# A change to a kernel

A Trainium2 kernel in Tile for eight cores. Each change is traced through the code before it is run; then its result is given, and at the end why.

## The reference

~~~python
import numpy as np
import jax
import jax.numpy as jnp
def _softmax(x, axis=-1):
    return jax.nn.softmax(x, axis=axis)
def _gelu(x):
    return jax.nn.gelu(x, approximate=True)
def _silu(x):
    return jax.nn.silu(x)
def _sigmoid(x):
    return jax.nn.sigmoid(x)
def _layernorm(x, axis=-1, eps=1e-05):
    m = jnp.mean(x, axis=axis, keepdims=True)
    v = jnp.var(x, axis=axis, keepdims=True)
    return (x - m) / jnp.sqrt(v + eps)
def _scatter_add(tgt, idx, src, axis=0):
    return tgt.at[idx].add(src)
def _segment_sum(src, seg, n):
    return jax.ops.segment_sum(src, seg, n)
kernel_name = 'mk_rec_standalone_d1_rec_r8_120f6f'
def setup_float32(seed: int=0):
    np.random.seed(seed)
    _w = jnp.asarray
    def _rec_inputs():
        import jax
        import jax.numpy as jnp
        _rk = jax.random.key(0)
        r_x = -0.000611745 + 1.00059 * jax.random.normal(jax.random.fold_in(_rk, 1), (2048, 39, 16), jnp.float32)
        return r_x
    r_x = _rec_inputs()
    def _L0_rec_setup():
        import jax, jax.numpy as jnp
        import numpy as np
        key = jax.random.key(0)
        k1, k2, k3 = jax.random.split(key, 3)
        B, M, D = (512, 39, 16)
        H = [128, 128]
        x = jax.random.normal(k1, (B, M, D), dtype=jnp.float32)
        W0 = jax.random.normal(k2, (1, M * M, H[0]), dtype=jnp.float32) * 0.05
        W1 = jax.random.normal(k3, (1, M * H[0], H[1]), dtype=jnp.float32) * 0.05
        return {'x': x, 'W0': W0, 'W1': W1}
    _L0_rec_all = _L0_rec_setup()
    _L0_rec_in = {k: v for k, v in _L0_rec_all.items() if k in ('W0', 'W1')}
    del _L0_rec_all
    return {'r_x': r_x, 'L0_rec_W0': _L0_rec_in['W0'], 'L0_rec_W1': _L0_rec_in['W1']}
def reference_float32(r_x, L0_rec_W0, L0_rec_W1):
    import jax
    import jax.numpy as jnp
    def _L0_rec_ref(x, W0, W1):
        import jax, jax.numpy as jnp
        import numpy as np
        m = x.shape[1]
        x0 = x
        xk = x
        outs = []
        for W in (W0, W1):
            Hk = xk.shape[1]
            Hn = W.shape[-1]
            Wr = W.reshape(m, Hk, Hn)
            xk = jnp.einsum('bid,bjd,ijh->bhd', x0, xk, Wr)
            outs.append(xk)
        result = jnp.concatenate(outs, axis=1)
        return jnp.sum(result, axis=-1)
    y = _L0_rec_ref(r_x, L0_rec_W0, L0_rec_W1)
    return y
_drawn_inputs = setup_float32
def setup_float32(seed=0):
    import zlib
    import numpy as np
    out = dict(_drawn_inputs(seed))
    spreads = {}
    factors = {}
    for name, (base, spread) in spreads.items():
        noise = np.random.default_rng([zlib.crc32(name.encode()), seed]).standard_normal(out[name].shape)
        drawn = base * np.exp(spread * noise) if base else spread * noise
        out[name] = jnp.asarray(drawn.astype(out[name].dtype))
    for name, factor in factors.items():
        out[name] = (out[name] * factor).astype(out[name].dtype)
    return out
def setup_inputs():
    return {k: jnp.asarray(v).astype(jnp.bfloat16) for k, v in setup_float32(0).items()}
def reference(**inputs):
    out = reference_float32(**{k: v.astype(jnp.float32) for k, v in inputs.items()})
    return jax.tree.map(lambda v: v.astype(jnp.bfloat16), out)
~~~

## The kernel

This version passes the check below.

~~~python
import numpy as np
import ml_dtypes
import concourse.bass as bass
from concourse import mybir
from concourse.replica_groups import get_cc_xor_peer_info
M = 39
SH = [(0, 0, 0), (1, 10, 19), (3, 18, 33), (16, 22, 28), (0, 7, None)]
PAIRS = [(0, 1), (0, 2), (1, 2), (0, 3), (1, 3), (2, 3), (0, 4)]
def input_shard_spec():
    return {"r_x": (("core_a", "core_b", "hbm"), None, None)}
def _consts():
    sel = np.zeros((2, 128, 5, 128), np.float32)
    for v in range(5):
        for k in range(3):
            if SH[v][k] is None:
                continue
            for i in range(M):
                src = (i + SH[v][k]) % M
                sel[0, src, v, k * M + i] = 1
                sel[1, M + src, v, k * M + i] = 1
    e39 = np.zeros((128, M), np.float32)
    for i in range(M):
        e39[i, i] = 1
    ident = np.eye(128, dtype=np.float32)
    mask = np.zeros((128, 2), np.float32)
    for p in range(128):
        mask[p, (p // 16) % 2] = 1
    blob = np.concatenate([sel[0, :, 0:2].reshape(128, 256), sel[1, :, 0:2].reshape(128, 256), sel[0, :, 2:5].reshape(128, 384), sel[1, :, 2:5].reshape(128, 384), e39, ident, np.zeros((128, 1), np.float32)], axis=1)
    idx = np.zeros((117, 14), np.uint32)
    for t, (u, v) in enumerate(PAIRS):
        for k in range(3):
            for i in range(M):
                if SH[v][k] is None or SH[u][k] is None:
                    continue
                p = (i + SH[u][k]) % M
                q = (i + SH[v][k]) % M
                idx[k * M + i, 2 * t] = p * M + q
                idx[k * M + i, 2 * t + 1] = q * M + p
    return blob.astype(ml_dtypes.bfloat16), idx, mask
def kernel(tc, ins, outs):
    nc = tc.nc
    with tc.manual_schedule():
        _body(tc, nc, ins, outs)
def _body(tc, nc, ins, outs):
    bf = mybir.dt.bfloat16
    f32 = mybir.dt.float32
    x, W0, W1, out = ins["r_x"], ins["L0_rec_W0"], ins["L0_rec_W1"], outs[0]
    blob, idxn, maskn = _consts()
    NB = blob.shape[1]
    cb = nc.inline_tensor(blob, name="cblob")
    ci = nc.inline_tensor(idxn, name="cidx")
    cm = nc.inline_tensor(maskn, name="cmask")
    KR = [117, 117, 117, 117, 117, 117, 78]
    TA = [0, 1, 2, 3, 4, 6, 5]
    TB = [0, 1, 2, 3, 5, 6, 4]
    POOLB = [5, 4]
    HWT = [1, 3, 6]
    A = nc.scalar.copy
    V = nc.vector.tensor_copy
    TT = ("T0", "T1", "T2", "T3")
    LL = ("L0", "L1", "L2", "L3")
    GM = ((0, 6), (6, 11), (11, 16))
    with tc.sbuf_pool(name="sb", bufs=1) as sb, tc.psum_pool(name="ps", bufs=1) as pp, \
            tc.tile_pool(name="dr", bufs=1, space=bass.MemoryType.DRAM) as dr:
        xsA = sb.tile([2 * M, 2, 512], bf, name="xsA")
        xsB = sb.tile([M, 128, 16], bf, name="xsB")
        xd = dr.tile([2 * M, 2048], bf, name="xd")
        cb0 = sb.tile([2 * M, 512], bf, name="cb0")
        cb1 = sb.tile([2 * M, 768], bf, name="cb1")
        cb2 = sb.tile([128, NB - 1280], bf, name="cb2")
        cit = sb.tile([128, 14], mybir.dt.uint32, name="cit")
        cmt = sb.tile([128, 2], f32, name="cmt")
        w0g = [sb.tile([128, 2, 128], bf, name=f"w0g{t}") for t in range(7)]
        w0s = [sb.tile([128, 128], bf, name=f"w0s{t}") for t in range(7)]
        w1 = [sb.tile([128, 13, 128], bf, name=f"w1_{p}") for p in range(3)]
        recv = [sb.tile([128, n, 256], bf, name=f"recv{k}") for k, n in enumerate((8, 3, 4))]
        ot = [sb.tile([128, 256], bf, name=f"ot{h}") for h in range(2)]
        warm = sb.tile([128, 512], bf, name="warm")
        scr = sb.tile([128, 8], bf, name="scr")
        XR = [117, 117, 117, 117, 78]
        XA = [sb.tile([128, 2048], bf, name=f"xA{v}") for v in range(5)]
        XB = [sb.tile([128, 2048], bf, name=f"xB{v}") for v in range(5)]
        Z = [[sb.tile([128, 2048], bf, name=f"z{t}h{h}") for t in range(7)] for h in range(2)]
        x1 = [[sb.tile([128, 4, 128], bf, name=f"x1h{h}k{k}") for k in range(4)] for h in range(2)]
        xb = [sb.tile([128, 16, 2, 40], bf, name=f"xb{h}") for h in range(2)]
        gs = [sb.tile([128, 40, 128], bf, name=f"gs{h}") for h in range(2)]
        def xtile(h, v, m):
            return (XA, XB)[h][v][:, m * 128:(m + 1) * 128]
        def load_xA(n):
            for g in range(2):
                b0 = 64 * n + 32 * g
                nc.sync.dma_start(out=xsA[g * M:(g + 1) * M, n].rearrange("p (b d) -> p b d", d=16), in_=x[b0:b0 + 32, :, :].rearrange("b i d -> i b d"))
        W0v = W0[0]
        def segs(t):
            for k, s in enumerate(SH[PAIRS[t][1]]):
                if s is None:
                    continue
                n = M - s
                if s == 0:
                    nc.sync.dma_start(out=w0g[t][0:M, 0], in_=bass.AP(W0v.tensor, W0v.offset, [[40 * 128, n], [1, 128]]))
                    continue
                nc.sync.dma_start(out=w0g[t][k * M:k * M + n], in_=bass.AP(W0v.tensor, W0v.offset + s * 128, [[40 * 128, n], [38 * s * 128, 2], [1, 128]]))
                if s:
                    nc.sync.dma_start(out=w0g[t][k * M + n:(k + 1) * M], in_=bass.AP(W0v.tensor, W0v.offset + n * 128, [[40 * 128, s], [38 * n * 128, 2], [1, 128]]))
        def xbload(v):
            nk = 3 if v < 4 else 2
            s0 = SH[v][0]
            st = SH[v][1] - SH[v][0]
            a = xd[:]
            nc.sync.dma_start(out=XB[v][0:nk * M], in_=bass.AP(a.tensor, a.offset + s0 * 2048, [[st * 2048, nk], [2048, M], [1, 2048]]))
        nc.sync.dma_start(out=cb0[:], in_=cb[0:2 * M, 0:512])
        load_xA(0)
        nc.sync.dma_start(out=cit[0:117], in_=ci[:, :])
        load_xA(1)
        nc.sync.dma_start(out=cb1[:], in_=cb[0:2 * M, 512:1280])
        nc.sync.dma_start(out=xsB[:], in_=x[128:256, :, :].rearrange("b i d -> i b d"))
        nc.sync.dma_start(out=cmt[:], in_=cm[:, :])
        nc.sync.dma_start(out=cb2[:], in_=cb[:, 1280:NB])
        segs(1)
        for k in range(2):
            nc.sync.dma_start(out=xd[k * M:(k + 1) * M], in_=xsB.rearrange("p b d -> p (b d)"))
        segs(3)
        xbload(0)
        xbload(1)
        segs(6)
        xbload(2)
        xbload(3)
        xbload(4)
        for p in range(3):
            nc.sync.dma_start(out=w1[p][:], in_=W1[0, 13 * 128 * p:13 * 128 * (p + 1)].rearrange("(i j) h -> j i h", j=128))
        nc.vector.memset(warm[:], 0.0)
        nc.gpsimd.memset(w0g[6][0:M, 1], 0.0)
        nc.scalar.copy(scr[:], warm[:, 0:8])
        for t in range(7):
            if t in HWT:
                continue
            for o in range(2):
                nc.gpsimd.indirect_dma_start(
                    out=w0g[t][0:117, o, :], out_offset=None, in_=W0[0],
                    in_offset=bass.IndirectOffsetOnAxis(ap=cit[0:117, 2 * t + o:2 * t + o + 1], axis=0))
        for h in range(2):
            for s in range(2):
                nc.gpsimd.tensor_copy(xb[h][:, :, s, 39:40], cmt[:, s:s + 1].unsqueeze(1).to_broadcast([128, 16, 1]))
        e39 = cb2[:, 0:39]
        ident = cb2[:, 39:167]
        def selw(v, g):
            c = (g * 256 + v * 128) if v < 2 else (g * 384 + (v - 2) * 128)
            return (cb0 if v < 2 else cb1)[:, c:c + 128]
        def bank(tag, nm):
            return pp.tile([128, 512], f32, name=nm, tag=tag)
        def selA(v, c, tag):
            n, g = c // 2, c % 2
            pt = bank(tag, f"psA{v}{c}")
            nc.tensor.matmul(pt[:], lhsT=selw(v, g), rhs=xsA[:, n], start=True, stop=True)
            return XA[v][0:XR[v], c * 512:(c + 1) * 512], pt[0:XR[v]]
        def zmul(h, t, eng, parts=1, which=None):
            u, v = PAIRS[t]
            r = KR[t]
            X = (XA, XB)[h]
            n = 2048 // parts
            for g in (range(parts) if which is None else (which,)):
                c = slice(g * n, (g + 1) * n)
                eng.tensor_mul(Z[h][t][0:r, c], X[u][0:r, c], X[v][0:r, c])
        def w0add(t):
            r = KR[t]
            nc.vector.tensor_add(w0s[t][0:r], w0g[t][0:r, 0], w0g[t][0:r, 1])
        def l1(h, pl, t):
            r = KR[t]
            T = (TA, TB)[h]
            for m in range(16):
                nc.tensor.matmul(pl[m // 4][:, (m % 4) * 128:(m % 4 + 1) * 128], lhsT=Z[h][t][0:r, m * 128:(m + 1) * 128], rhs=w0s[t][0:r],
                                 start=(t == T[0] and m % 4 == 0), stop=(t == T[-1]), skip_group_check=True)
        def x1ev(h, pl, engs):
            for k in range(4):
                engs[k](x1[h][k].rearrange("p a b -> p (a b)"), pl[k][:])
        def xt(h, tags):
            px = [bank(tags[k], f"px{h}{k}") for k in range(2)]
            for m in range(16):
                nc.tensor.matmul(px[m // 8][:, (m % 8) * M:(m % 8 + 1) * M], lhsT=xtile(h, 0, m)[0:117], rhs=e39[0:117], start=True, stop=True)
            for k in range(2):
                for s in range(2):
                    nc.scalar.mul(xb[h][:, 8 * k:8 * k + 8, s, 0:M], px[k][:, 0:312].rearrange("p (m i) -> p m i", i=M), cmt[:, s:s + 1])
        def gpass(h, k, tags, engs):
            m0, m1 = GM[k]
            nm = m1 - m0
            pg = [bank(tags[q], f"pg{h}{k}{q}") for q in range(4)]
            for m in range(m0, m1):
                for q in range(4):
                    nc.tensor.matmul(pg[q][:, (m - m0) * 80:(m - m0 + 1) * 80], lhsT=x1[h][m // 4][32 * q:32 * q + 32, m % 4],
                                     rhs=xb[h][32 * q:32 * q + 32, m].rearrange("p s i -> p (s i)"), start=True, stop=True)
            gv = gs[h].rearrange("p i (m q s) -> p q m s i", q=4, s=2)
            for q in range(4):
                engs[q](gv[:, q, m0:m1], pg[q][:, 0:80 * nm].rearrange("p (m s i) -> p m s i", s=2, i=40))
        def w1mm(po, h, i0, i1):
            for i in range(i0, i1):
                nc.tensor.matmul(po[:, 0:128], lhsT=gs[h][:, i], rhs=w1[i // 13][:, i % 13], start=(i == 0), stop=(i == M - 1))
        def r1mm(h, tag):
            pr = bank(tag, f"pr{h}")
            nc.tensor.matmul(pr[:, 0:128], lhsT=gs[h][:, M], rhs=ident, start=True, stop=True)
            A(ot[h][:, 0:128], pr[:, 0:128])
        pw = bank("L3", "pw")
        def dummy(n):
            for _ in range(n):
                nc.tensor.matmul(pw[:], lhsT=warm[:, 0:128], rhs=warm[:], start=True, stop=True)
        dummy(7)
        ev = {}
        for v, c, tag in ((0, 0, "T0"), (1, 0, "T1"), (0, 1, "T2"), (1, 1, "T3"), (0, 2, "L0"), (1, 2, "L1"), (0, 3, "L2"), (1, 3, "L3")):
            ev[v, c] = selA(v, c, tag)
        for c in range(4):
            A(*ev[0, c])
            (A if c == 2 else V)(*ev[1, c])
            if c == 1:
                zmul(0, 0, nc.vector, 2, 0)
        def sels(f, v, tags):
            es = [f(v, k, tags[k]) for k in range(4)]
            for e in es:
                A(*e)
        sels(selA, 2, TT)
        sels(selA, 3, LL)
        zmul(0, 0, nc.vector, 2, 1)
        w0add(0)
        plA = [bank(t, f"plA{t}") for t in TT]
        l1(0, plA, 0)
        zmul(0, 1, nc.vector, 2)
        w0add(1)
        l1(0, plA, 1)
        sels(selA, 4, LL)
        zmul(0, 2, nc.vector)
        w0add(2)
        l1(0, plA, 2)
        zmul(0, 5, nc.gpsimd)
        zmul(0, 3, nc.vector)
        w0add(3)
        l1(0, plA, 3)
        xt(0, LL[0:2])
        zmul(0, 4, nc.vector)
        w0add(4)
        l1(0, plA, 4)
        zmul(0, 6, nc.vector)
        w0add(6)
        w0add(5)
        l1(0, plA, 6)
        l1(0, plA, 5)
        for t in POOLB:
            zmul(1, t, nc.gpsimd)
        for t in TB:
            if t not in POOLB:
                zmul(1, t, nc.vector)
        x1ev(0, plA, (A, A, A, A))
        plB = [bank(t, f"plB{t}") for t in LL]
        l1(1, plB, TB[0])
        l1(1, plB, TB[1])
        gpass(0, 0, TT, (A, V, A, V))
        l1(1, plB, TB[2])
        l1(1, plB, TB[3])
        gpass(0, 1, TT, (A, V, A, V))
        l1(1, plB, TB[4])
        gpass(0, 2, TT, (A, V, A, V))
        xt(1, TT[2:4])
        l1(1, plB, TB[5])
        l1(1, plB, TB[6])
        x1ev(1, plB, (A, V, A, V))
        poA = bank("L0", "poA")
        gpass(1, 0, TT, (A, V, A, V))
        w1mm(poA, 0, 0, 12)
        gpass(1, 1, ("T0", "L1", "L2", "L3"), (A, V, A, A))
        w1mm(poA, 0, 12, 24)
        gpass(1, 2, ("T1", "T2", "T3", "T0"), (V, A, V, A))
        w1mm(poA, 0, 24, M)
        V(ot[0][:, 128:256], poA[:, 0:128])
        r1mm(0, "L2")
        r1mm(1, "L3")
        poB = bank("L1", "poB")
        w1mm(poB, 1, 0, M)
        A(ot[1][:, 128:256], poB[:, 0:128])
        ov = out[:, :].rearrange("(r h p) f -> h p r f", r=8, h=2)
        SG = {r: (1 if r < 4 else 2) for r in range(1, 8)}
        with tc.collective(replica_groups=[list(range(8))], shared_outs=[r[:] for r in recv], sems=3) as cc:
            for arm in tc.SwitchCoreId([mybir.EngineType.Pool, mybir.EngineType.SP], n=128):
                r = arm.logical % 8
                if r == 0:
                    cc.wait_entry_barrier(synchronizes=[t[:] for t in recv])
                    nc.sync.dma_start(out=ov[0, :, 0], in_=ot[0][:])
                    cc.wait_inc(cc.sems[0], 7 * 8, acquire=[recv[0][:]])
                    nc.sync.dma_start(out=ov[0, :, 1:8], in_=recv[0][:, 1:8])
                    nc.sync.dma_start(out=ov[1, :, 0], in_=ot[1][:])
                    cc.wait_inc(cc.sems[1], 3 * 8, acquire=[recv[1][:]])
                    nc.sync.dma_start(out=ov[1, :, 1:4], in_=recv[1][:, 0:3])
                    cc.wait_inc(cc.sems[2], 4 * 8, acquire=[recv[2][:]])
                    nc.sync.dma_start(out=ov[1, :, 4:8], in_=recv[2][:])
                else:
                    pi = get_cc_xor_peer_info(arm.logical, r, node_id_4=arm.node_id_4)
                    mask, n = 0, 0
                    for bit in range(16):
                        if (pi.peer_dma_mask >> bit) & 1 and n < 8:
                            mask |= 1 << bit
                            n += 1
                    k = SG[r]
                    for h, dst, sem in ((0, recv[0][:, r], cc.sems[0]), (1, recv[k][:, r - 1 if k == 1 else r - 4], cc.sems[k])):
                        cc.remote_dma(dst, ot[h][:], remote_sem=sem, pid=pi.peer_pid, routing_id=pi.peer_routing_id, dma_engine_mask=mask)
~~~

## The check

Each version is built for the chip and then run in the instruction-level simulator with its race detector on. The run must end, and the outputs must be finite and agree with the reference within bounds. A version can fail by a data race, a semaphore race, a deadlock, NaN or inf, wrong values, a read of memory that it has not written, or a refusal by the build. The simulator fills memory that was never written with NaN and refuses most reads of bytes that still belong to an earlier tile. Tile gives a tile its slot at its first write; tiles of one tag take their slots in the order in which the code first writes them, while other ready work may be reordered; a deadlock over slots is found when the kernel is built. The race detector takes semaphore waits and drains, with what follows from them, as order. Queue order serves between TensorE's matmuls and transposes, except in the row-tile case below; on another engine it does not order a compute instruction's write after an earlier compute instruction's read, whatever the distance. It also counts as data races, when nothing orders them, two engines on one PSUM bank and 32-partition quadrant, reads included; two matmuls from different row tiles of one tiling mode into one bank and quadrant; and two Pool instructions in which different Q7 cores both read or both write the same 16 partitions, the cores being counted from each operand's start partition. A wait on an engine's compute instruction covers its earlier compute instructions. Most reads of SBUF or PSUM bytes last written under another tensor's name are refused, padding included.

## Change 1, to the kernel above

~~~diff
--- before.py
+++ after.py
@@ -4,38 +4,42 @@
 from concourse import mybir
 from concourse.replica_groups import get_cc_xor_peer_info
 M = 39
-SH = [(0, 0, 0), (1, 10, 19), (3, 18, 33), (16, 22, 28), (0, 7, None)]
-PAIRS = [(0, 1), (0, 2), (1, 2), (0, 3), (1, 3), (2, 3), (0, 4)]
+SH = [(0, 0, 0), (1, 10, 19), (3, 18, 33), (16, 22, 28)]
+PAIRS = [(0, 1), (0, 2), (1, 2), (0, 3), (1, 3), (2, 3)]
 def input_shard_spec():
     return {"r_x": (("core_a", "core_b", "hbm"), None, None)}
+NX = 11
+EX = [7, 0, 0, None]
+L = M - NX
+U = [list(range(NX, M)) * 2, list(range(NX, M)) + [(i + 7) % M for i in range(NX, M)]]
+def _rows(v):
+    r = [(i + SH[v][k]) % M for k in range(3) for i in range(M)]
+    return r if EX[v] is None else r + list(range(EX[v], EX[v] + NX))
 def _consts():
-    sel = np.zeros((2, 128, 5, 128), np.float32)
-    for v in range(5):
-        for k in range(3):
-            if SH[v][k] is None:
-                continue
-            for i in range(M):
-                src = (i + SH[v][k]) % M
-                sel[0, src, v, k * M + i] = 1
-                sel[1, M + src, v, k * M + i] = 1
+    sel = np.zeros((2, 128, 4, 128), np.float32)
+    for v in range(4):
+        for r, src in enumerate(_rows(v)):
+            sel[0, src, v, r] = 1
+            sel[1, M + src, v, r] = 1
+    selu = np.zeros((128, 2, 128), np.float32)
+    for u in range(2):
+        for g in range(2):
+            for r, src in enumerate(U[u]):
+                selu[g * M + src, u, 64 * g + r] = 1
     e39 = np.zeros((128, M), np.float32)
     for i in range(M):
         e39[i, i] = 1
     ident = np.eye(128, dtype=np.float32)
-    mask = np.zeros((128, 2), np.float32)
+    mask = np.zeros((128, 3), np.float32)
     for p in range(128):
         mask[p, (p // 16) % 2] = 1
-    blob = np.concatenate([sel[0, :, 0:2].reshape(128, 256), sel[1, :, 0:2].reshape(128, 256), sel[0, :, 2:5].reshape(128, 384), sel[1, :, 2:5].reshape(128, 384), e39, ident, np.zeros((128, 1), np.float32)], axis=1)
-    idx = np.zeros((117, 14), np.uint32)
-    for t, (u, v) in enumerate(PAIRS):
-        for k in range(3):
-            for i in range(M):
-                if SH[v][k] is None or SH[u][k] is None:
-                    continue
-                p = (i + SH[u][k]) % M
-                q = (i + SH[v][k]) % M
-                idx[k * M + i, 2 * t] = p * M + q
-                idx[k * M + i, 2 * t + 1] = q * M + p
+        mask[p, 2] = 1 if p < 3 * M else 0
+    blob = np.concatenate([sel[0, :, 0:2].reshape(128, 256), sel[1, :, 0:2].reshape(128, 256), sel[0, :, 2:4].reshape(128, 256), sel[1, :, 2:4].reshape(128, 256), selu.reshape(128, 256), e39, ident, np.zeros((128, 1), np.float32)], axis=1)
+    idx = np.zeros((128, 14), np.uint32)
+    for t, (u, v) in enumerate(PAIRS[:6]):
+        for r, (p, q) in enumerate(zip(_rows(u), _rows(v))):
+            idx[r, 2 * t] = p * M + q
+            idx[r, 2 * t + 1] = q * M + p
     return blob.astype(ml_dtypes.bfloat16), idx, mask
 def kernel(tc, ins, outs):
     nc = tc.nc
@@ -50,7 +54,7 @@
     cb = nc.inline_tensor(blob, name="cblob")
     ci = nc.inline_tensor(idxn, name="cidx")
     cm = nc.inline_tensor(maskn, name="cmask")
-    KR = [117, 117, 117, 117, 117, 117, 78]
+    KR = [128, 117, 128, 117, 117, 117]
     TA = [0, 1, 2, 3, 4, 6, 5]
     TB = [0, 1, 2, 3, 5, 6, 4]
     POOLB = [5, 4]
@@ -69,7 +73,7 @@
         cb1 = sb.tile([2 * M, 768], bf, name="cb1")
         cb2 = sb.tile([128, NB - 1280], bf, name="cb2")
         cit = sb.tile([128, 14], mybir.dt.uint32, name="cit")
-        cmt = sb.tile([128, 2], f32, name="cmt")
+        cmt = sb.tile([128, 3], f32, name="cmt")
         w0g = [sb.tile([128, 2, 128], bf, name=f"w0g{t}") for t in range(7)]
         w0s = [sb.tile([128, 128], bf, name=f"w0s{t}") for t in range(7)]
         w1 = [sb.tile([128, 13, 128], bf, name=f"w1_{p}") for p in range(3)]
@@ -77,10 +81,11 @@
         ot = [sb.tile([128, 256], bf, name=f"ot{h}") for h in range(2)]
         warm = sb.tile([128, 512], bf, name="warm")
         scr = sb.tile([128, 8], bf, name="scr")
-        XR = [117, 117, 117, 117, 78]
-        XA = [sb.tile([128, 2048], bf, name=f"xA{v}") for v in range(5)]
-        XB = [sb.tile([128, 2048], bf, name=f"xB{v}") for v in range(5)]
-        Z = [[sb.tile([128, 2048], bf, name=f"z{t}h{h}") for t in range(7)] for h in range(2)]
+        XR = [128, 128, 128, 117]
+        XA = [sb.tile([128, 2048], bf, name=f"xA{v}") for v in range(4)]
+        XB = [sb.tile([128, 2048], bf, name=f"xB{v}") for v in range(4)]
+        XU = [[sb.tile([128, 1024], bf, name=f"xu{u}h{h}") for u in range(2)] for h in range(2)]
+        Z = [[sb.tile([128, 2048 if t < 6 else 1024], bf, name=f"z{t}h{h}") for t in range(7)] for h in range(2)]
         x1 = [[sb.tile([128, 4, 128], bf, name=f"x1h{h}k{k}") for k in range(4)] for h in range(2)]
         xb = [sb.tile([128, 16, 2, 40], bf, name=f"xb{h}") for h in range(2)]
         gs = [sb.tile([128, 40, 128], bf, name=f"gs{h}") for h in range(2)]
@@ -93,24 +98,29 @@
         W0v = W0[0]
         def segs(t):
             for k, s in enumerate(SH[PAIRS[t][1]]):
-                if s is None:
-                    continue
                 n = M - s
-                if s == 0:
-                    nc.sync.dma_start(out=w0g[t][0:M, 0], in_=bass.AP(W0v.tensor, W0v.offset, [[40 * 128, n], [1, 128]]))
-                    continue
                 nc.sync.dma_start(out=w0g[t][k * M:k * M + n], in_=bass.AP(W0v.tensor, W0v.offset + s * 128, [[40 * 128, n], [38 * s * 128, 2], [1, 128]]))
-                if s:
-                    nc.sync.dma_start(out=w0g[t][k * M + n:(k + 1) * M], in_=bass.AP(W0v.tensor, W0v.offset + n * 128, [[40 * 128, s], [38 * n * 128, 2], [1, 128]]))
+                nc.sync.dma_start(out=w0g[t][k * M + n:(k + 1) * M], in_=bass.AP(W0v.tensor, W0v.offset + n * 128, [[40 * 128, s], [38 * n * 128, 2], [1, 128]]))
+        def segs6():
+            for b in (0, 64):
+                nc.sync.dma_start(out=w0g[6][b:b + L, 0], in_=bass.AP(W0v.tensor, W0v.offset + 40 * NX * 128, [[40 * 128, L], [1, 128]]))
+                nc.sync.dma_start(out=w0g[6][b + L:b + L + 21], in_=bass.AP(W0v.tensor, W0v.offset + (40 * NX + 7) * 128, [[40 * 128, 21], [266 * 128, 2], [1, 128]]))
+                nc.sync.dma_start(out=w0g[6][b + L + 21:b + 2 * L], in_=bass.AP(W0v.tensor, W0v.offset + 32 * 128, [[40 * 128, 7], [38 * 32 * 128, 2], [1, 128]]))
         def xbload(v):
-            nk = 3 if v < 4 else 2
             s0 = SH[v][0]
             st = SH[v][1] - SH[v][0]
             a = xd[:]
-            nc.sync.dma_start(out=XB[v][0:nk * M], in_=bass.AP(a.tensor, a.offset + s0 * 2048, [[st * 2048, nk], [2048, M], [1, 2048]]))
+            nc.sync.dma_start(out=XB[v][0:3 * M], in_=bass.AP(a.tensor, a.offset + s0 * 2048, [[st * 2048, 3], [2048, M], [1, 2048]]))
+            if EX[v] is not None:
+                nc.sync.dma_start(out=XB[v][3 * M:128], in_=xd[EX[v]:EX[v] + NX])
+        def xuload():
+            a = xd[:]
+            for u in range(2):
+                for g in range(2):
+                    nc.sync.dma_start(out=XU[1][u][64 * g:64 * g + 2 * L], in_=bass.AP(a.tensor, a.offset + NX * 2048 + 1024 * g, [[7 * u * 2048, 2], [2048, L], [1, 1024]]))
         nc.sync.dma_start(out=cb0[:], in_=cb[0:2 * M, 0:512])
         load_xA(0)
-        nc.sync.dma_start(out=cit[0:117], in_=ci[:, :])
+        nc.sync.dma_start(out=cit[:], in_=ci[:, :])
         load_xA(1)
         nc.sync.dma_start(out=cb1[:], in_=cb[0:2 * M, 512:1280])
         nc.sync.dma_start(out=xsB[:], in_=x[128:256, :, :].rearrange("b i d -> i b d"))
@@ -122,29 +132,31 @@
         segs(3)
         xbload(0)
         xbload(1)
-        segs(6)
         xbload(2)
+        segs6()
         xbload(3)
-        xbload(4)
+        xuload()
         for p in range(3):
             nc.sync.dma_start(out=w1[p][:], in_=W1[0, 13 * 128 * p:13 * 128 * (p + 1)].rearrange("(i j) h -> j i h", j=128))
         nc.vector.memset(warm[:], 0.0)
-        nc.gpsimd.memset(w0g[6][0:M, 1], 0.0)
+        nc.gpsimd.memset(w0g[6][:], 0.0)
+        for u in range(2):
+            nc.gpsimd.memset(XU[1][u][32:64], 0.0)
         nc.scalar.copy(scr[:], warm[:, 0:8])
         for t in range(7):
             if t in HWT:
                 continue
             for o in range(2):
                 nc.gpsimd.indirect_dma_start(
-                    out=w0g[t][0:117, o, :], out_offset=None, in_=W0[0],
-                    in_offset=bass.IndirectOffsetOnAxis(ap=cit[0:117, 2 * t + o:2 * t + o + 1], axis=0))
+                    out=w0g[t][0:KR[t], o, :], out_offset=None, in_=W0[0],
+                    in_offset=bass.IndirectOffsetOnAxis(ap=cit[0:KR[t], 2 * t + o:2 * t + o + 1], axis=0))
         for h in range(2):
             for s in range(2):
                 nc.gpsimd.tensor_copy(xb[h][:, :, s, 39:40], cmt[:, s:s + 1].unsqueeze(1).to_broadcast([128, 16, 1]))
         e39 = cb2[:, 0:39]
         ident = cb2[:, 39:167]
         def selw(v, g):
-            c = (g * 256 + v * 128) if v < 2 else (g * 384 + (v - 2) * 128)
+            c = g * 256 + (v % 2) * 128
             return (cb0 if v < 2 else cb1)[:, c:c + 128]
         def bank(tag, nm):
             return pp.tile([128, 512], f32, name=nm, tag=tag)
@@ -153,7 +165,14 @@
             pt = bank(tag, f"psA{v}{c}")
             nc.tensor.matmul(pt[:], lhsT=selw(v, g), rhs=xsA[:, n], start=True, stop=True)
             return XA[v][0:XR[v], c * 512:(c + 1) * 512], pt[0:XR[v]]
+        def selu(u, n, tag):
+            pt = bank(tag, f"psu{u}{n}")
+            nc.tensor.matmul(pt[:], lhsT=cb1[:, 512 + u * 128:640 + u * 128], rhs=xsA[:, n], start=True, stop=True)
+            return XU[0][u][:, n * 512:(n + 1) * 512], pt[:]
         def zmul(h, t, eng, parts=1, which=None):
+            if t == 6:
+                eng.tensor_mul(Z[h][6][0:64 + 2 * L], XU[h][0][0:64 + 2 * L], XU[h][1][0:64 + 2 * L])
+                return
             u, v = PAIRS[t]
             r = KR[t]
             X = (XA, XB)[h]
@@ -162,13 +181,24 @@
                 c = slice(g * n, (g + 1) * n)
                 eng.tensor_mul(Z[h][t][0:r, c], X[u][0:r, c], X[v][0:r, c])
         def w0add(t):
-            r = KR[t]
+            if t == 2:
+                nc.vector.scalar_tensor_tensor(w0s[t][:], w0g[t][:, 0], cmt[:, 2:3], w0g[t][:, 1], mybir.AluOpType.mult, mybir.AluOpType.add)
+                return
+            r = KR[t] if t < 6 else 64 + 2 * L
             nc.vector.tensor_add(w0s[t][0:r], w0g[t][0:r, 0], w0g[t][0:r, 1])
         def l1(h, pl, t):
-            r = KR[t]
             T = (TA, TB)[h]
-            for m in range(16):
-                nc.tensor.matmul(pl[m // 4][:, (m % 4) * 128:(m % 4 + 1) * 128], lhsT=Z[h][t][0:r, m * 128:(m + 1) * 128], rhs=w0s[t][0:r],
+            for j in range(16):
+                m = j
+                if t == 6:
+                    m = (j // 8) * 8 + (j % 2) * 4 + (j // 2) % 4 if h == 0 else (j % 2) * 8 + j // 2
+                    g, n = (m // 4 % 2, m // 8) if h == 0 else (m // 8, m // 4 % 2)
+                    rows = slice(64 * g, 64 * g + 2 * L)
+                    lhsT = Z[h][t][rows, n * 512 + (m % 4) * 128:n * 512 + (m % 4 + 1) * 128]
+                else:
+                    rows = slice(0, KR[t])
+                    lhsT = Z[h][t][rows, m * 128:(m + 1) * 128]
+                nc.tensor.matmul(pl[m // 4][:, (m % 4) * 128:(m % 4 + 1) * 128], lhsT=lhsT, rhs=w0s[t][rows],
                                  start=(t == T[0] and m % 4 == 0), stop=(t == T[-1]), skip_group_check=True)
         def x1ev(h, pl, engs):
             for k in range(4):
@@ -224,7 +254,9 @@
         zmul(0, 1, nc.vector, 2)
         w0add(1)
         l1(0, plA, 1)
-        sels(selA, 4, LL)
+        es = [selu(k % 2, k // 2, LL[k]) for k in range(4)]
+        for e in es:
+            A(*e)
         zmul(0, 2, nc.vector)
         w0add(2)
         l1(0, plA, 2)
@@ -256,8 +288,8 @@
         gpass(0, 1, TT, (A, V, A, V))
         l1(1, plB, TB[4])
         gpass(0, 2, TT, (A, V, A, V))
+        l1(1, plB, TB[5])
         xt(1, TT[2:4])
-        l1(1, plB, TB[5])
         l1(1, plB, TB[6])
         x1ev(1, plB, (A, V, A, V))
         poA = bank("L0", "poA")
~~~

### Trace

1. The hunks, in order.
- `SH`/`PAIRS` lose the fifth view and seventh pair. `NX`, `EX`, `L` = 28, `U` and `_rows` are new.
- `_consts`: `sel` has 4 views, `selu` is new, the mask has 3 columns, `idx` has 128 rows.
- `KR`, `cmt`, `XR`, `XA`, `XB`: new sizes. `XU` is new. `Z[h][6]` is 1024 wide.
- `segs` is simplified; `segs6`, `xuload` and a wider `xbload` are added; `cit` is loaded whole.
- The load order changes. Pool memsets cover `w0g[6][:]` and `XU[1][u][32:64]`. Gathers take `KR[t]` rows.
- `selw` changes; `selu`, the t = 6 branch of `zmul`, the t = 2 branch of `w0add`, and row-split `l1` are new.
- `selu` evictions replace `selA` 4 on tags LL. `xt(1, ...)` moves below `l1(1, plB, TB[5])`.

2. Blob columns. 256+256+256+256 for `sel`, then 256 for `selu`, makes 1280; 39+128+1 follow, so NB is 1448 and `cb2` holds 168. `cb1` takes 512:1280: g = 0 at 0, g = 1 at 256, `selu` at 512. `selw` gives g·256 + (v % 2)·128, and `selu` reads 512 + u·128. These match, and every read lies in DMA-written columns.

3. Do the pairs still cover everything once? Pair 0's extra rows are (7+i, i) for i = 0..10. Pair 2's are (i, i) for i = 0..10, where both gathers fetch the same row; mask column 2 is 0 from partition 117, so the first copy is dropped and the diagonal counts once. `U` supplies (i, i) and (i, i+7) for i = 11..38. Coverage of the diagonal and of shift 7 is complete, provided that t = 6 contributes.

4. Offsets in `segs6`. The diagonal is at 40i, from 440, for 28 rows. Shift 7 without wrap is 40i+7, from 447, for 21 rows (i = 11..31); its mirror is 40i+273, a distance of 266. The wrap has i = 32+j, q = j: 40j+32, with the mirror at 40j+1248, a distance of 1216 = 38·32. All are right, and each lands at b..b+56 for b = 0 and 64.

5. Column indices of t = 6. For h = 0, group g and n hold batches 64n+32g onward, hence m//4 = 2n+g; the code uses g = m//4 % 2, n = m//8. For h = 1, `xuload` puts columns 1024g onward in group g, hence g = m//8. The local column is n·512 + (m % 4)·128 in both. j = 0, 1, 15 give m = 0, 4, 15 for h = 0 and 0, 8, 15 for h = 1, each in range.

6. Do the two row tiles, at partitions 0 and 64, meet in one PSUM bank? The Trainium skill on PSUM says that different row tiles of one tiling mode collide there. For h = 0, banks 0 and 2 get g = 0, and banks 1 and 3 get g = 1. For h = 1, banks 0 and 1 get g = 0, and banks 2 and 3 get g = 1. Each bank sees one of the row tiles from t = 6; the neighbouring t values use the full array, another mode. The split by bank closes this.

7. Who writes `w0g[6]`, and in what order? The printed sequence is:
`xbload(2)`, `segs6()`, `xbload(3)`, `xuload()`, the W1 loads, `nc.vector.memset(warm[:], 0.0)`, `nc.gpsimd.memset(w0g[6][:], 0.0)`.
The memset comes after the six DMAs in the code and now covers all 128 partitions and both slots. Before, it covered only `[0:M, 1]`, which `segs(6)` left alone: that wrote `[0:39, 0]` and both slots of partitions 39..77. So the order was harmless then.

8. Is the overlap a race or an ordered overwrite? Tile tracks write-after-write from the access history in traced order and supplies the semaphore, so the memset waits for the DMAs and then clears their data. Does anything refill the tile? The gather loop has `if t in HWT: continue`, and HWT is [1, 3, 6]; `segs6` has one call. So `w0add(6)` adds zero to zero over partitions 0..119, and `w0s[6]` is all zero.

9. The same question for `XU[1][u]`. `xuload` writes partitions 0:56 and 64:120, and the later `memset(XU[1][u][32:64], 0.0)` also clears 32..55, loaded rows. Partitions 56..63 need the zeros because `zmul` reads them; 32..55 lose data. This alone would harm half of the output, though the zero weights already remove that product.

10. Can the waits form a cycle? Pool waits on Sync DMAs whose sources are `x`, `xd`, W0 and constants. None of those DMAs waits on a Pool result, so Pool merely starts its gathers late. No hang follows.

11. Remaining reads. `XU[0]` is evicted over all 128 partitions from a matmul with 128 output partitions. `XB` 0..2 get partitions 117:128 from `xd`. `XA` 0..2 evict 128 rows. `Z[1][6]` reads 0..119, all written. `scalar_tensor_tensor` has SBUF inputs starting at partition 0 with an fp32 [128, 1] scalar, legal for VectorE. Nothing is left as NaN.

12. PSUM tags. `selu` creates four LL tiles after `selA` 3 is evicted and before `xt(0, LL[0:2])`, the place of the old `selA` 4. `xt(1, TT[2:4])` still follows `gpass(0, 2, TT, ...)` and precedes `gpass(1, 0, TT, ...)`; moving it past one `l1`, which uses only LL, leaves the T order unchanged. No slot cycle.

13. Size of the error. With t = 6 zero, 28 of 39 diagonal terms and 28 symmetric shift-7 pairs vanish: 28 + 56 = 84 of 1521 weight terms in the first layer. The resulting `x1` then feeds the second layer. That is a relative error of the order of tens of percent, far beyond bf16 rounding.

14. Weighing. The overwrite is certain on every schedule because program order fixes its direction and Tile enforces it. The access stays ordered, so a race is the lesser possibility, and the result is finite. The forecast is wrong values.

Verdict before the run: it gives wrong values (chance of passing: 4 in 100).

### Result

The version gave wrong values.

~~~text
AssertionError: relative error 3.431986e-01 > 2e-2
assert 0.3431986289180206 < 0.02
~~~

## Trying a fix

Steps 7 to 9 found it: the late memsets of `w0g[6][:]` and `XU[1][u][32:64]` erase DMA-loaded rows, so 3.431986e-01 exceeds 2e-2. The zeros must precede `segs6()` and `xuload()`; starting the `XU` memset at partition 0 also keeps one Q7 core per 16 partitions.

~~~diff
--- before.py
+++ after.py
@@ -119,4 +119,7 @@
                 for g in range(2):
                     nc.sync.dma_start(out=XU[1][u][64 * g:64 * g + 2 * L], in_=bass.AP(a.tensor, a.offset + NX * 2048 + 1024 * g, [[7 * u * 2048, 2], [2048, L], [1, 1024]]))
+        nc.gpsimd.memset(w0g[6][:], 0.0)
+        for u in range(2):
+            nc.gpsimd.memset(XU[1][u][0:64], 0.0)
         nc.sync.dma_start(out=cb0[:], in_=cb[0:2 * M, 0:512])
         load_xA(0)
@@ -140,7 +143,4 @@
             nc.sync.dma_start(out=w1[p][:], in_=W1[0, 13 * 128 * p:13 * 128 * (p + 1)].rearrange("(i j) h -> j i h", j=128))
         nc.vector.memset(warm[:], 0.0)
-        nc.gpsimd.memset(w0g[6][:], 0.0)
-        for u in range(2):
-            nc.gpsimd.memset(XU[1][u][32:64], 0.0)
         nc.scalar.copy(scr[:], warm[:, 0:8])
         for t in range(7):
~~~

The DMAs now land after the zeros. What stays zero is slot 1 of the diagonal rows and partitions 56..63, which `w0add(6)` and `zmul(1, 6, ...)` read. The new waits of Sync on Pool cannot close a cycle, because these memsets come first on Pool and wait for nothing. Space is unchanged. The remaining risk is an indexing slip in the t = 6 path, which zero weights had hidden; steps 4 and 5 check out on a recount. Chance of passing: 89 in 100.

The patched version passed the check.

The run confirms that zeroing before the loads closes the fault, and that the t = 6 indexing holds within the bound; the patched version was not run on a chip. The patch cures the fault and keeps the whole change. Its price is that Sync's `segs6()` and the group 0 loads of `xuload()` now wait for Pool memsets. Widening the `XU` memset from `[32:64]` to `[0:64]` was not tested apart, so its need is not proven. The error of 3.431986e-01 comes from the `w0g[6]` memset alone: while `w0s[6]` is zero, the rows erased in `XU[1][u]` change nothing in the output.

## Why change 1 failed

Of two writes to the same bytes, the later one in program order stands: Tile makes the memset wait for the loads and then clear them, on every schedule and without a race. The rule comes from Tile's dependency tracking, the direction from the code. In the earlier passing kernel the late memset was safe, because it covered only `[0:M, 1]`, which `segs(6)` never wrote. A chip would compute the same wrong values (not run), because the order comes from the program.

The trace in hindsight. The forecast was right. Steps 7 and 8 decided it. Step 9 is false in "This alone would harm half of the output": `[32:64]` touches only group 0, whose rows 0 to 55 feed 1024 of the 2048 columns of h = 1. That is 64 of 256 batches per core, a quarter; group 1, at 64 to 119, keeps its rows. The result fits step 13's "tens of percent". The patched version supports steps 6 and 12, as it keeps that row split and tag order and passed. Step 10 is borne out by the failing run, which ended and gave values; in the patched version the wait runs the other way, from the loads to the Pool memsets.

To carry over. When a memset that used to fill a gap is widened to the whole tile, check whether it still stands after the loads into that tile: an ordered later write erases them without any race.
